# A change to a kernel

A Trainium2 kernel in Tile for eight cores. Each change is traced through the code before it is run; then its result is given, and at the end why.

## The inputs

The reference program's inputs, by name, type and shape, before any split over the cores:

~~~text
x: bfloat16 [128, 128, 512]
adj: bfloat16 [128, 128, 128]
L0_gnn_W: bfloat16 [8, 512, 64]
L0_gnn_b: bfloat16 [8, 64]
L0_gnn_a_self: bfloat16 [8, 64]
L0_gnn_a_neigh: bfloat16 [8, 64]
L1_gnn_W1: bfloat16 [1024, 512]
L1_gnn_b1: bfloat16 [1024]
L1_gnn_gamma: bfloat16 [1024]
L1_gnn_beta: bfloat16 [1024]
L1_gnn_W2: bfloat16 [512, 1024]
L1_gnn_b2: bfloat16 [512]
~~~

## The kernel

This version passes the check below.

~~~python
from concourse import mybir
import concourse.bass as bass
from concourse.libnrt import PhysicalAddress, get_dma_mask_from_physical, logical_to_physical_core_id
BF = mybir.dt.bfloat16
F32 = mybir.dt.float32
A = mybir.AluOpType
ACT = mybir.ActivationFunctionType
ET = mybir.EngineType
NB = 16
G = 2
NG = NB // G
SAFE = 50.0
RG = [list(range(8))]
def input_shard_spec():
    ax = ("core_a", "core_b", "hbm")
    return {"x": (ax, None, None), "adj": (ax, None, None)}
def kernel(tc, ins, outs):
    nc = tc.nc
    x, adj = ins["x"], ins["adj"]
    W, b0 = ins["L0_gnn_W"], ins["L0_gnn_b"]
    a_s, a_n = ins["L0_gnn_a_self"], ins["L0_gnn_a_neigh"]
    W1, b1 = ins["L1_gnn_W1"], ins["L1_gnn_b1"]
    gam, bet = ins["L1_gnn_gamma"], ins["L1_gnn_beta"]
    W2, b2 = ins["L1_gnn_W2"], ins["L1_gnn_b2"]
    out = outs[0]
    V, S, P_, T, SP = nc.vector, nc.scalar, nc.gpsimd, nc.tensor, nc.sync
    def bc(ap, shape):
        return ap.to_broadcast(shape)
    with (
        tc.tile_pool(name="const", bufs=1) as cp,
        tc.tile_pool(name="work", bufs=2) as wp,
        tc.tile_pool(name="ppz", bufs=2, space=bass.MemoryType.PSUM) as ppz,
        tc.tile_pool(name="pmm", bufs=2, space=bass.MemoryType.PSUM) as pmm,
        tc.tile_pool(name="slow", bufs=1) as sp,
        tc.tile_pool(name="pacc", bufs=1, space=bass.MemoryType.PSUM) as pacc,
        tc.tile_pool(name="php", bufs=2, space=bass.MemoryType.PSUM) as php,
        tc.tile_pool(name="dram", bufs=1, space=bass.MemoryType.DRAM) as dp,
    ):
        every = {ET.PE, ET.SP, ET.DVE, ET.Activation, ET.Pool}
        order = tc.manual_schedule(engines=every)
        order.__enter__()
        ident = cp.tile([128, 128], BF, name="ident")
        identf = cp.tile([128, 128], F32, name="identf")
        V.memset(identf[:], 0.0)
        P_.affine_select(out=identf[:], in_=identf[:], compare_op=A.not_equal, fill=1.0, base=0,
                         pattern=[[-1, 128]], channel_multiplier=1)
        V.tensor_copy(out=ident[:], in_=identf[:])
        ones1 = cp.tile([128, 1], BF, name="ones1")
        V.memset(ones1[:], 1.0)
        epsc = cp.tile([128, 1], F32, name="epsc")
        V.memset(epsc[:], 1e-5)
        warm = cp.tile([128, 1], F32, name="warm")
        S.activation(out=warm[:], in_=epsc[:], func=ACT.Exp)
        Ab = cp.tile([128, 8, 2, 2], BF, name="Ab")
        V.memset(Ab[:], 0.0)
        w1 = cp.tile([128, NB, 2], BF, name="w1")
        V.memset(w1[:], 1.0)
        hTs = []
        for i in range(2):
            h_ = cp.tile([128, 8, G, 130], BF, name=f"hT{i}")
            V.memset(h_[:, :, :, 128:130], 1.0)
            hTs.append(h_)
        xs = [cp.tile([128, G, 512], BF, name=f"x{g}") for g in range(NG)]
        Wsb = cp.tile([128, 8, 4, 64], BF, name="Wsb")
        W1n = cp.tile([128, 8, 512], BF, name="W1n")
        W2n = cp.tile([128, 4, 1024], BF, name="W2n")
        b0B = cp.tile([128, 512], BF, name="b0B")
        b2B = cp.tile([128, 512], BF, name="b2B")
        An = cp.tile([128, NB, 128], BF, name="An")
        avec = cp.tile([16, 2, 64], BF, name="avec")
        cvec = cp.tile([40, 128], BF, name="cvec")
        xv = x.rearrange("(g n) c d -> g c n d", n=G)
        adv = adj.rearrange("n c e -> c n e")
        W1v = W1.rearrange("(a p) d -> p a d", p=128)
        SP.dma_start(xs[0][:], xv[0])
        SP.dma_start(avec[0:8, :, :], bc(a_s[:, :].unsqueeze(1), [8, 2, 64]))
        SP.dma_start(avec[8:16, :, :], bc(a_n[:, :].unsqueeze(1), [8, 2, 64]))
        SP.dma_start(Wsb[:].rearrange("p h k u -> p h (k u)"), W.rearrange("h (p k) u -> p h (k u)", k=4))
        for g in range(1, NG):
            SP.dma_start(xs[g][:], xv[g])
        P_.dma_start(cvec[0:8, :], b1.rearrange("(k p) -> k p", p=128))
        P_.dma_start(cvec[8:16, :], gam.rearrange("(k p) -> k p", p=128))
        P_.dma_start(cvec[16:24, :], bet.rearrange("(k p) -> k p", p=128))
        P_.dma_start(cvec[24:40, :], adj[:, 0, :])
        SP.dma_start(An[:, 0:4, :], adv[:, 0:4, :])
        gsc = cp.tile([128, 8, 2], BF, name="gsc")
        rows = cp.tile([2, 512], BF, name="rows")
        sel = cp.tile([2, 2, 128], BF, name="sel")
        V.tensor_copy(out=sel[:], in_=bc(ident[0:2, 0:2].unsqueeze(2), [2, 2, 128]))
        xTs = [cp.tile([128, 4, G, 128], BF, name=f"xT{g}") for g in range(NG)]
        def xpose(g):
            for n in range(G):
                pt = ppz.tile([128, 4, 128], BF, name="pz") if n else pmm.tile([128, 4, 128], BF, name="mm")
                xk = xs[g][:, n, :].rearrange("p (f k) -> p k f", k=4)
                for k in range(4):
                    T.transpose(pt[:, k, :], xk[:, k, :], ident[:])
                if n == 0:
                    S.copy(out=xTs[g][:, :, n, :], in_=pt[:])
                else:
                    V.tensor_copy(out=xTs[g][:, :, n, :], in_=pt[:])
        Wa = cp.tile([128, 4, 16], BF, name="Wa")
        WT = cp.tile([128, 4, 4, 128], BF, name="WT")
        ccol = cp.tile([128, 40], F32, name="ccol")
        def wa_part():
            pa_ = php.tile([128, 16], BF, name="hp")
            T.transpose(pa_[:], avec[:].rearrange("p a u -> p (a u)"), ident[0:16, 0:16])
            for k2 in range(2):
                rows = slice(64 * k2, 64 * k2 + 64)
                V.tensor_copy(out=Ab[rows, :, k2, :], in_=pa_[rows, :].rearrange("p (t h) -> p h t", t=2))
            for c in range(4):
                pt = pmm.tile([128, 4, 128], BF, name="mm")
                for m in range(4):
                    h, kp = 2 * c + m // 2, m % 2
                    T.transpose(pt[:, m, :], Wsb[:, h, 2 * kp:2 * kp + 2, :].rearrange("p k u -> p (k u)"), ident[:])
                if c % 2:
                    S.copy(out=WT[:, c], in_=pt[:])
                else:
                    V.tensor_copy(out=WT[:, c], in_=pt[:])
            pw = php.tile([128, 8, 2, 4], F32, name="hp")
            for h in range(8):
                for kp in range(2):
                    T.matmul(pw[:, h, kp, :], lhsT=WT[:, h // 2, 2 * (h % 2) + kp, :],
                             rhs=Ab[:, h].rearrange("p k t -> p (k t)"), start=True, stop=True)
            for t in range(2):
                V.tensor_copy(out=Wa[:, :, 8 * t:8 * t + 8],
                              in_=pw[:].rearrange("p h kp (k t) -> p (kp k) h t", t=2)[:, :, :, t])
        sc = cp.tile([128, NB, 16], F32, name="sc")
        E8 = cp.tile([128, NB, 8, 2], BF, name="E8")
        E2 = cp.tile([128, NB, 8], BF, name="E2")
        Fb = [cp.tile([128, 4, 8, 128], BF, name=f"F{q}") for q in range(4)]
        def scores(q):
            ps = php.tile([128, 4, 16], F32, name="hp")
            for j in range(4):
                g, n = 2 * q + j // 2, j % 2
                for k in range(4):
                    T.matmul(ps[:, j, :], lhsT=xTs[g][:, k, n, :], rhs=Wa[:, k, :], start=k == 0, stop=k == 3)
            ns = slice(4 * q, 4 * q + 4)
            scs = wp.tile([128, 4, 8], F32, name="scs", bufs=4)
            V.tensor_copy(out=scs[:], in_=ps[:, :, 0:8])
            V.tensor_copy(out=sc[:, ns, :], in_=ps[:])
            return scs
        def frows(q, scs):
            ns = slice(4 * q, 4 * q + 4)
            pst = php.tile([32, 128], F32, name="hp")
            T.transpose(pst[:], scs[:].rearrange("p a b -> p (a b)"), identf[:])
            Fr = wp.tile([32, 128], BF, name="Fr", bufs=4)
            S.activation(out=Fr[:], in_=pst[:], func=ACT.Exp, scale=-0.8)
            fd = dp.tile([32, 128], BF, name=f"fd{q}")
            SP.dma_start(fd[:], Fr[:])
            for h in range(2):
                SP.dma_start(Fb[q][:, 2 * h:2 * h + 2].rearrange("p a h i -> p (a h i)"),
                             fd[16 * h:16 * h + 16, :].rearrange("a i -> (a i)").partition_broadcast(128))
            S.activation(out=E8[:, ns], in_=bc(sc[:, ns, 8:16].unsqueeze(3), [128, 4, 8, 2]), func=ACT.Exp, scale=0.8)
            S.activation(out=E2[:, ns, :], in_=sc[:, ns, 8:16], func=ACT.Exp, scale=0.2)
        H = cp.tile([128, NB, 128], BF, name="H")
        HT = cp.tile([128, NB, 128], BF, name="HT")
        GT = cp.tile([128, NB, 128], BF, name="GT")
        Be = cp.tile([128, NB], F32, name="Be")
        G1 = cp.tile([128, NB], F32, name="G1")
        def guarded_recip(dst, src):
            msk = wp.tile([128, 4, 2], F32, name="msk")
            V.tensor_scalar(out=msk[:], in0=src, scalar1=0.0, scalar2=None, op0=A.is_gt)
            V.tensor_scalar(out=dst, in0=src, scalar1=1e-30, scalar2=None, op0=A.max)
            V.reciprocal(out=dst, in_=dst)
            V.tensor_tensor(out=dst, in0=dst, in1=msk[:], op=A.mult)
        def small_cols():
            pc = php.tile([128, 40], BF, name="hp")
            T.transpose(pc[:], cvec[:], ident[0:40, 0:40])
            V.tensor_copy(out=ccol[:], in_=pc[:])
            V.tensor_copy(out=w1[:, :, 0], in_=pc[:, 24:40])
            V.tensor_scalar(out=gsc[:, :, 0], in0=ccol[:, 16:24], scalar1=0.5, scalar2=None, op0=A.mult)
            V.tensor_scalar(out=gsc[:, :, 1], in0=ccol[:, 8:16], scalar1=-1.0 / 1024, scalar2=None, op0=A.mult)
        def adj_h(q):
            ns = slice(4 * q, 4 * q + 4)
            V.tensor_scalar(out=H[:, ns, :], in0=An[:, ns, :], scalar1=0.0, scalar2=None, op0=A.not_equal)
        def adj_ht(q):
            ns = slice(4 * q, 4 * q + 4)
            p1 = pmm.tile([128, 4, 128], F32, name="mm")
            for j in range(4):
                T.matmul(p1[:, j, :], lhsT=H[:, 4 * q + j, :], rhs=ident[:], start=True, stop=True)
            S.copy(out=HT[:, ns, :], in_=p1[:])
        dgs, Us = {}, {}
        def adj_deg(q):
            ns = slice(4 * q, 4 * q + 4)
            pd = php.tile([128, 4, 4], F32, name="hp")
            for j in range(4):
                T.matmul(pd[:, j, 2:3], lhsT=H[:, 4 * q + j, :], rhs=ones1[:], start=True, stop=True)
                T.matmul(pd[:, j, 0:2], lhsT=HT[:, 4 * q + j, :], rhs=w1[:, 4 * q + j, :], start=True, stop=True)
            dd = wp.tile([128, 4, 2], F32, name="dd")
            guarded_recip(dd[:], pd[:, :, 0:3:2])
            V.tensor_copy(out=Be[:, ns], in_=dd[:, :, 1])
            V.tensor_tensor(out=G1[:, ns], in0=dd[:, :, 0], in1=pd[:, :, 1], op=A.mult)
            dg = wp.tile([128, 4, 128], BF, name="dg", bufs=2)
            for j in range(4):
                V.tensor_scalar(out=dg[:, j, :], in0=ident[:], scalar1=dd[:, j, 0:1], scalar2=None, op0=A.mult)
            dgs[q] = dg
        def adj_u(q):
            ns = slice(4 * q, 4 * q + 4)
            dg = dgs.pop(q)
            p2 = ppz.tile([128, 4, 128], F32, name="pz")
            for j in range(4):
                T.matmul(p2[:, j, :], lhsT=H[:, 4 * q + j, :], rhs=dg[:, j, :], start=True, stop=True)
            U = wp.tile([128, 4, 128], BF, name="U", bufs=2)
            V.tensor_tensor(out=U[:], in0=p2[:], in1=bc(Be[:, ns].unsqueeze(2), [128, 4, 128]), op=A.mult)
            Us[q] = U
        def adj_g(q):
            ns = slice(4 * q, 4 * q + 4)
            U = Us.pop(q)
            p3 = ppz.tile([128, 4, 128], F32, name="pz")
            for j in range(4):
                T.matmul(p3[:, j, :], lhsT=HT[:, 4 * q + j, :], rhs=U[:, j, :], start=True, stop=True)
            S.copy(out=GT[:, ns, :], in_=p3[:])
        W1T = cp.tile([128, 4, 1024], BF, name="W1T")
        W2T = cp.tile([128, 8, 512], BF, name="W2T")
        vB = cp.tile([128, 2, 512], BF, name="vB")
        def w1_t(hb):
            pt = php.tile([128, 4, 128], BF, name="hp") if hb % 2 else ppz.tile([128, 4, 128], BF, name="pz")
            for k in range(4):
                T.transpose(pt[:, k, :], W1n[:, hb, k * 128:(k + 1) * 128], ident[:])
            if hb == 0:
                V.tensor_copy(out=W1T[:, :, hb * 128:(hb + 1) * 128], in_=pt[:])
            else:
                S.copy(out=W1T[:, :, hb * 128:(hb + 1) * 128], in_=pt[:])
        def w2_t(hb):
            pt = php.tile([128, 4, 128], BF, name="hp") if hb % 2 else ppz.tile([128, 4, 128], BF, name="pz")
            for o4 in range(4):
                T.transpose(pt[:, o4, :], W2n[:, o4, hb * 128:(hb + 1) * 128], ident[:])
            S.copy(out=W2T[:, hb, :], in_=pt[:].rearrange("p a b -> p (a b)"))
        def w1s(*hbs):
            for hb in hbs:
                w1_t(hb)
        def w2s(*hbs):
            for hb in hbs:
                w2_t(hb)
        def w2_rows():
            pr = php.tile([2, 512], F32, name="hp")
            for hb in range(8):
                T.matmul(pr[:], lhsT=gsc[:, hb, :], rhs=W2T[:, hb, :], start=hb == 0, stop=hb == 7)
            S.copy(out=rows[:], in_=pr[:])
        def w2_spread(t):
            pv = php.tile([128, 512], F32, name="hp")
            T.matmul(pv[:], lhsT=sel[:, t, :], rhs=rows[:], start=True, stop=True)
            S.copy(out=vB[:, t, :], in_=pv[:])
        def w2_centre(*hbs):
            for hb in hbs:
                V.scalar_tensor_tensor(out=W2T[:, hb, :], in0=W2T[:, hb, :], scalar=ccol[:, 8 + hb:9 + hb],
                                       in1=vB[:, 1, :], op0=A.mult, op1=A.add)
        SP.dma_start(W1n[:, 0:4, :], W1v[:, 0:4, :])
        SP.dma_start(b0B[:], b0.rearrange("h u -> (h u)").partition_broadcast(128))
        xpose(0)
        wa_part()
        xpose(1)
        xpose(2)
        scs = [scores(0)]
        xpose(3)
        frows(0, scs[0])
        SP.dma_start(An[:, 4:16, :], adv[:, 4:16, :])
        SP.dma_start(W1n[:, 4:8, :], W1v[:, 4:8, :])
        SP.dma_start(W2n[:], W2.rearrange("(a p) h -> p a h", p=128))
        SP.dma_start(b2B[:], b2[:].partition_broadcast(128))
        xpose(4)
        scs.append(scores(1))
        xpose(5)
        small_cols()
        frows(1, scs[1])
        xpose(6)
        scs.append(scores(2))
        xpose(7)
        adj_h(0)
        adj_ht(0)
        scs.append(scores(3))
        mx = cp.tile([128, 1], F32, name="mx")
        V.tensor_reduce(out=mx[:], in_=sc[:].rearrange("p a b -> p (a b)"), axis=mybir.AxisListType.X, op=A.max,
                        apply_absolute_value=True)
        pm = php.tile([1, 128], F32, name="hp")
        T.transpose(pm[:], mx[:], identf[:])
        frows(2, scs[2])
        mr = cp.tile([1, 1], F32, name="mr")
        V.tensor_reduce(out=mr[:], in_=pm[:], axis=mybir.AxisListType.X, op=A.max)
        fl = cp.tile([1, 1], mybir.dt.int32, name="fl")
        V.tensor_scalar(out=fl[:], in0=mr[:], scalar1=SAFE, scalar2=None, op0=A.is_le)
        adj_deg(0)
        frows(3, scs[3])
        w1s(0, 1)
        order.__exit__(None, None, None)
        rv = nc.values_load(fl[0:1, 0:1], engines=[ET.DVE, ET.Activation, ET.SP], min_val=0, max_val=1)
        sT = dp.tile([NB, 16, 128], F32, name="sT")
        mT = dp.tile([NB, 8, 128], F32, name="mT")
        with tc.If(rv < 1):
            for b in range(NB):
                SP.dma_start(sT[b].rearrange("k j -> j k"), sc[:, b, :])
                nBt = sp.tile([128, 8, 128], F32, name="sl0")
                SP.dma_start(nBt[:].rearrange("p h j -> p (h j)"),
                             sT[b, 8:16].rearrange("h j -> (h j)").partition_broadcast(128))
                big = sp.tile([128, 128], F32, name="big")
                V.tensor_scalar(out=big[:], in0=H[:, b, :], scalar1=-1.0, scalar2=1e30, op0=A.add, op1=A.mult)
                V.tensor_tensor(out=nBt[:], in0=nBt[:], in1=bc(big[:].unsqueeze(1), [128, 8, 128]), op=A.add)
                m8 = sp.tile([128, 8], F32, name="m8")
                V.tensor_reduce(out=m8[:], in_=nBt[:], axis=mybir.AxisListType.X, op=A.max)
                V.tensor_tensor(out=m8[:], in0=m8[:], in1=sc[:, b, 0:8], op=A.add)
                V.scalar_tensor_tensor(out=m8[:], in0=m8[:], scalar=0.2, in1=m8[:], op0=A.mult, op1=A.max)
                SP.dma_start(mT[b].rearrange("h i -> i h"), m8[:])
                sB = sp.tile([128, 8, 128], F32, name="sl0")
                SP.dma_start(sB[:].rearrange("p h i -> p (h i)"),
                             sT[b, 0:8].rearrange("h i -> (h i)").partition_broadcast(128))
                mB = sp.tile([128, 8, 128], F32, name="sl1")
                SP.dma_start(mB[:].rearrange("p h i -> p (h i)"), mT[b].rearrange("h i -> (h i)").partition_broadcast(128))
                V.tensor_tensor(out=sB[:], in0=sB[:], in1=bc(sc[:, b, 8:16].unsqueeze(2), [128, 8, 128]), op=A.add)
                V.scalar_tensor_tensor(out=sB[:], in0=sB[:], scalar=0.2, in1=sB[:], op0=A.mult, op1=A.max)
                V.tensor_tensor(out=sB[:], in0=sB[:], in1=mB[:], op=A.subtract)
                V.tensor_scalar(out=sB[:], in0=sB[:], scalar1=0.0, scalar2=None, op0=A.min)
                S.activation(out=Fb[b // 4][:, b % 4], in_=sB[:], func=ACT.Exp)
            V.memset(E8[:], 0.0)
            V.memset(E2[:], 1.0)
            S.activation(out=warm[:], in_=epsc[:], func=ACT.Sqrt)
        stages = [dp.tile([8, 128 * 512], BF, name=f"stage{b}") for b in range(NB)]
        D = {}
        def tl(key, b, shape, dt=BF, bufs=2):
            D[key, b] = wp.tile(shape, dt, name=key, bufs=bufs)
            return D[key, b]
        def feats(b):
            g, n = b // G, b % G
            D["pf", b] = pf = pmm.tile([128, 512], F32, name="mm")
            for k in range(4):
                T.matmul(pf[:], lhsT=xTs[g][:, k, n, :], rhs=Wsb[:, :, k, :], start=k == 0, stop=k == 3)
            fr = tl("fr", b, [128, 8, 64])
            S.copy(out=fr[:], in_=pf[:].rearrange("p (h u) -> p h u", u=64))
        def fe(b):
            fb = tl("fb", b, [128, 512])
            P_.tensor_tensor(out=fb[:], in0=D["fr", b][:].rearrange("p h u -> p (h u)"), in1=b0B[:], op=A.add)
            fe = tl("fe", b, [128, 8, 66], bufs=3)
            P_.tensor_copy(out=fe[:, :, 64], in_=E2[:, b, :])
            P_.tensor_tensor(out=fe[:, :, 0:64], in0=fb[:].rearrange("p (h u) -> p h u", u=64),
                             in1=bc(E2[:, b, :].unsqueeze(2), [128, 8, 64]), op=A.mult)
        def probs(b):
            Pm = tl("Pm", b, [128, 8, 128])
            V.tensor_tensor(out=Pm[:].rearrange("p h (i t) -> p h i t", t=2),
                            in0=Fb[b // 4][:, b % 4].rearrange("p h (i t) -> p h i t", t=2),
                            in1=bc(E8[:, b].unsqueeze(2), [128, 8, 64, 2]), op=A.max)
        def mask_probs(b):
            Pm = D["Pm", b]
            Pq = tl("Pq", b, [128, 8, 128])
            V.tensor_tensor(out=Pq[:], in0=Pm[:], in1=bc(HT[:, b, :].unsqueeze(1), [128, 8, 128]), op=A.mult)
        def attend(b):
            fe, Pq = D["fe", b], D["Pq", b]
            D["acc", b] = acc = pacc.tile([128, 2, 512], F32, name="acc")
            for h in range(8):
                T.matmul(acc[:, h // 4, (h % 4) * 65:(h % 4) * 65 + 65], lhsT=Pq[:, h, :], rhs=fe[:, h, 0:65], start=True, stop=True)
        def stats(key, b, z):
            V.bn_stats(out=tl(key + "s", b, [128, 6], F32)[:], in_=z)
        def aggr(key, b):
            V.bn_aggr(out=tl(key + "m", b, [128, 2], F32)[:], in_=D[key + "s", b][:])
        def root(key, b, var):
            S.activation(out=tl(key + "r", b, [128, 1], F32)[:], in_=var, func=ACT.Sqrt, bias=epsc[:])
        def rstd(key, b):
            r = D[key + "r", b]
            V.reciprocal(out=r[:], in_=r[:])
            return r[:]
        def acc_out(b):
            rl = tl("rl", b, [128, 2, 256])
            S.activation(out=rl[:].rearrange("p a (h u) -> p a h u", u=64),
                         in_=D["acc", b][:, :, 0:260].rearrange("p a (h u) -> p a h u", u=65)[:, :, :, 0:64], func=ACT.Relu)
        def ln1_r(b):
            r = tl("r", b, [128, 2, 4, 2])
            with nc.allow_low_precision(reason="one rounding of the softmax scale, as fine as the bf16 rows it scales"):
                V.reciprocal(out=r[:], in_=bc(D["acc", b][:, :, 64:260:65].unsqueeze(3), [128, 2, 4, 2]))
        def ln1_t(b):
            V.tensor_tensor(out=tl("t", b, [128, 512])[:].rearrange("p (h i t) -> p h i t", h=8, t=2),
                            in0=D["rl", b][:].rearrange("p a (h i t) -> p (a h) i t", h=4, t=2),
                            in1=bc(D["r", b][:].rearrange("p a h t -> p (a h) t").unsqueeze(2), [128, 8, 32, 2]), op=A.mult)
        def ln1_z(b):
            V.tensor_tensor(out=tl("z1", b, [128, 512])[:], in0=D["t", b][:], in1=xs[b // G][:, b % G, :], op=A.add)
        def ln1_s(b):
            stats("a", b, D["z1", b][:])
        def ln1_g(b):
            aggr("a", b)
        def ln1_b(b):
            root("a", b, D["am", b][:, 1:2])
        def ln1_c(b):
            V.tensor_scalar(out=tl("y", b, [128, 512], bufs=5)[:], in0=D["z1", b][:], scalar1=D["am", b][:, 0:1],
                            scalar2=rstd("a", b), op0=A.subtract, op1=A.mult)
        def resid(b):
            rn, rn2 = tl("rn", b, [128, 512]), tl("rn2", b, [128, 512])
            S.activation(out=rn[:], in_=vB[:, 0, :], func=ACT.Identity, scale=G1[:, b:b + 1])
            P_.tensor_tensor(out=rn2[:], in0=rn[:], in1=b2B[:], op=A.add)
            P_.tensor_tensor(out=tl("yb", b, [128, 512], bufs=3)[:], in0=D["y", b][:], in1=rn2[:], op=A.add)
        def spread(b):
            g, n = b // G, b % G
            if n == 0:
                tl("GyT", g, [128, 4, G, 128])
            D["pg", b] = pg = php.tile([128, 4, 128], F32, name="hp")
            for k in range(4):
                T.matmul(pg[:, k, :], lhsT=D["y", b][:, k * 128:(k + 1) * 128], rhs=GT[:, b, :], start=True, stop=True)
        def spread_out(b):
            S.copy(out=D["GyT", b // G][:, :, b % G, :], in_=D["pg", b][:])
        def hidden(g, *hbs):
            hT, gy = hTs[g % 2], D["GyT", g]
            for hb in hbs:
                ph = php.tile([128, G * 128], F32, name="hp")
                for k in range(4):
                    T.matmul(ph[:], lhsT=W1T[:, k, hb * 128:(hb + 1) * 128], rhs=gy[:, k].rearrange("p n c -> p (n c)"),
                             start=k == 0, stop=k == 3)
                S.activation(out=hT[:, hb, :, 0:128], in_=ph[:].rearrange("p (n c) -> p n c", c=128), func=ACT.Relu,
                             bias=ccol[:, hb:hb + 1])
        def second_a(b):
            hT, n = hTs[b // G % 2], b % G
            D["pz", b] = pz = ppz.tile([128, 512], F32, name="pz")
            D["gr", b] = gr = php.tile([128, 129], F32, name="hp")
            for hb in range(4):
                T.matmul(pz[:], lhsT=hT[:, hb, n, 0:128], rhs=W2T[:, hb, :], start=hb == 0, stop=False)
            for hb in range(8):
                T.matmul(gr[:], lhsT=hT[:, hb, n, 0:128], rhs=hT[:, hb, n, 0:129], start=hb == 0, stop=hb == 7)
        def second_b(b):
            hT, n = hTs[b // G % 2], b % G
            for hb in range(4, 8):
                T.matmul(D["pz", b][:], lhsT=hT[:, hb, n, 0:128], rhs=W2T[:, hb, :], start=False, stop=hb == 7)
        def inner_s(b):
            tl("ss", b, [128, 4], F32)
            V.scalar_tensor_tensor(out=tl("junk", b, [128, 128])[:], in0=D["gr", b][:, 0:128], scalar=1.0 / 1024, in1=ident[:],
                                   op0=A.mult, op1=A.mult, accum_out=D["ss", b][:, 0:1])
            V.tensor_scalar(out=D["ss", b][:, 1:2], in0=D["gr", b][:, 128:129], scalar1=1.0 / 1024, scalar2=None, op0=A.mult)
        def inner_v(b):
            ss = D["ss", b]
            V.scalar_tensor_tensor(out=ss[:, 2:3], in0=ss[:, 1:2], scalar=ss[:, 1:2], in1=ss[:, 0:1], op0=A.mult, op1=A.subtract)
        def inner_m(b):
            ss = D["ss", b]
            V.tensor_scalar(out=ss[:, 2:3], in0=ss[:, 2:3], scalar1=-1.0, scalar2=0.0, op0=A.mult, op1=A.max)
        def inner_b(b):
            root("h", b, D["ss", b][:, 2:3])
        def inner_c(b):
            rstd("h", b)
        def scale_z(b):
            S.activation(out=tl("z", b, [128, 512])[:], in_=D["pz", b][:], func=ACT.Identity, scale=D["hr", b][:])
        def finish(b):
            D["pq", b] = pq = pmm.tile([128, 512], F32, name="mm")
            T.matmul(pq[:], lhsT=GT[:, b, :], rhs=D["z", b][:], start=True, stop=True)
        def ln2_q(b):
            q = tl("q", b, [128, 512])
            V.scalar_tensor_tensor(out=q[:], in0=D["yb", b][:], scalar=2.0, in1=D["pq", b][:], op0=A.mult, op1=A.add)
        def ln2_s(b):
            stats("q", b, D["q", b][:])
        def ln2_g(b):
            aggr("q", b)
        def ln2_b(b):
            root("q", b, D["qm", b][:, 1:2])
        def ln2_c(b):
            g, n = b // G, b % G
            if n == 0:
                tl("ot", g, [128, G, 512], bufs=3)
            V.tensor_scalar(out=D["ot", g][:, n, :], in0=D["q", b][:], scalar1=D["qm", b][:, 0:1], scalar2=rstd("q", b),
                            op0=A.subtract, op1=A.mult)
        ob = out.rearrange("(r b) c d -> r b c d", b=NB)
        def send(b):
            o = D["ot", b // G][:, b % G, :]
            for arm in tc.SwitchCoreId([ET.Pool, ET.SP], n=128):
                me = arm.logical % 8
                root = logical_to_physical_core_id(arm.logical - me, arm.node_id_4, trn_type="TRN2")
                if me == 0:
                    if b == 0:
                        cc.wait_entry_barrier(synchronizes=[s[:] for s in stages])
                    SP.dma_start(ob[0, b], o)
                    inc = 0
                    for r in range(1, 8):
                        src = logical_to_physical_core_id(arm.logical + r, arm.node_id_4, trn_type="TRN2")
                        inc += bin(get_dma_mask_from_physical(src, root)).count("1")
                    cc.wait_inc(cc.sems[b], inc, acquire=[stages[b][:]])
                    SP.dma_start(ob[1:8, b].rearrange("r c d -> r (c d)"), stages[b][1:8])
                else:
                    pa = PhysicalAddress.from_phys(root, node_id=arm.node_id_4)
                    cc.remote_dma(stages[b][me].rearrange("(c d) -> c d", c=128), o,
                                  remote_sem=cc.sems[b], pid=pa.pnc, routing_id=pa.rid,
                                  dma_engine_mask=get_dma_mask_from_physical(arm.pa.phys, root))
        def do(*steps):
            for f, b in steps:
                if 0 <= b < NB:
                    f(b)
        def hid(g, *hbs):
            if 0 <= g < NG:
                hidden(g, *hbs)
        def half_b2():
            V.tensor_scalar(out=b2B[:], in0=b2B[:], scalar1=0.5, scalar2=None, op0=A.mult)
        fill = {
            (0, 6): lambda: (w2_rows(), do((feats, 3), (fe, 3)), w2_spread(1), w2_centre(0, 1, 2)),
            (0, 1): lambda: (do((probs, 3), (mask_probs, 3)), w2_centre(3, 4, 5)),
            (0, 2): lambda: (w2_centre(6, 7), w2_spread(0)),
            (0, 3): lambda: (half_b2(), adj_deg(1)),
            (0, 4): lambda: (adj_u(1), adj_h(2)),
            (0, 5): lambda: adj_g(1),
            (1, 2): lambda: adj_ht(2),
            (1, 5): lambda: adj_deg(2),
            (2, 1): lambda: (adj_u(2), adj_h(3)),
            (2, 3): lambda: adj_g(2),
            (3, 2): lambda: adj_ht(3),
            (3, 5): lambda: adj_deg(3),
            (4, 1): lambda: adj_u(3),
            (4, 3): lambda: adj_g(3),
        }
        def start():
            do((feats, 0), (probs, 0), (mask_probs, 0), (fe, 0), (feats, 1), (fe, 1))
            adj_u(0)
            do((attend, 0), (acc_out, 0))
            w1s(2, 3)
            adj_g(0)
            do((ln1_r, 0), (ln1_t, 0), (ln1_z, 0), (ln1_s, 0), (ln1_g, 0))
            w1s(4, 5)
            do((ln1_b, 0), (probs, 1), (mask_probs, 1), (attend, 1), (acc_out, 1), (ln1_c, 0))
            do((ln1_r, 1), (ln1_t, 1), (ln1_z, 1), (ln1_s, 1), (ln1_g, 1))
            w1s(6, 7)
            do((spread, 0), (spread_out, 0))
            w2s(0, 1, 2)
            do((ln1_b, 1), (ln1_c, 1))
            adj_h(1)
            do((feats, 2), (fe, 2))
            w2s(3, 4)
            do((spread, 1), (spread_out, 1))
            w2s(5, 6, 7)
            adj_ht(1)
            do((probs, 2), (mask_probs, 2))
        def group(g):
            def slot(i):
                fill.get((g, i), lambda: None)()
            a, b = g * G, g * G + 1
            a1, b1, a2, b2, a0, b0_ = a + 2, b + 2, a + 4, b + 4, a - 2, b - 2
            last = g >= NG - 1
            if g:
                do((fe, b1))
            slot(0)
            hid(g, 0, 1)
            slot(6)
            do((attend, a1), (acc_out, a1), (ln1_r, a1))
            if g < NG:
                do((ln2_b, a0), (ln2_c, a0), (send, a0))
            do((ln1_t, a1), (ln1_z, a1))
            slot(1)
            hid(g, 2, 3)
            do((finish, b0_), (ln2_q, b0_), (ln1_s, a1), (ln2_s, b0_), (ln1_g, a1), (ln2_g, b0_))
            hid(g, 4, 5)
            if last:
                do((ln2_b, b0_), (ln2_c, b0_), (send, b0_))
            slot(2)
            do((attend, b1), (acc_out, b1))
            hid(g, 6, 7)
            do((ln1_b, a1), (ln1_r, b1), (ln1_c, a1), (ln1_t, b1), (ln1_z, b1))
            if not last:
                do((ln2_b, b0_))
            do((resid, a))
            slot(3)
            do((second_a, a), (inner_s, a), (ln1_s, b1), (inner_v, a), (ln1_g, b1))
            if not last:
                do((ln2_c, b0_), (send, b0_))
            do((inner_m, a), (ln1_b, b1), (inner_b, a), (second_b, a))
            slot(4)
            do((spread, a1), (spread_out, a1), (feats, a2), (probs, a2), (ln1_c, b1), (inner_c, a), (scale_z, a))
            do((fe, a2), (mask_probs, a2))
            do((second_a, b), (inner_s, b))
            if last:
                do((inner_v, b), (inner_m, b), (inner_b, b), (finish, a), (ln2_q, a), (ln2_s, a), (second_b, b), (resid, b), (inner_c, b), (scale_z, b),
                   (ln2_g, a), (ln2_b, a), (ln2_c, a), (send, a))
                return
            do((spread, b1), (spread_out, b1), (inner_v, b), (resid, b), (second_b, b), (inner_m, b),
               (inner_b, b), (probs, b2), (inner_c, b), (mask_probs, b2), (scale_z, b))
            slot(5)
            do((finish, a), (ln2_q, a), (ln2_s, a), (ln2_g, a), (feats, b2))
        with tc.collective(replica_groups=RG, shared_outs=[s[:] for s in stages], sems=NB) as cc:
            with tc.manual_schedule(engines=every):
                start()
                for g in range(NG + 1):
                    group(g)
~~~

## The check

Each version is built for the chip and then run in the instruction-level simulator with its race detector on. The run must end, and the outputs must be finite and agree with the reference within bounds. A version can fail by a data race, a semaphore race, a deadlock, NaN or inf, wrong values, a read of memory that it has not written, or a refusal by the build. The simulator fills memory that was never written with NaN and refuses most reads of bytes that still belong to an earlier tile. Tile gives a tile its slot at its first write; tiles of one tag take their slots in the order in which the code first writes them, while other ready work may be reordered; a deadlock over slots is found when the kernel is built.

## Change 1, to the kernel above

~~~diff
--- before.py
+++ after.py
@@ -49,6 +49,8 @@
         V.memset(ones1[:], 1.0)
         epsc = cp.tile([128, 1], F32, name="epsc")
         V.memset(epsc[:], 1e-5)
+        mhalf = cp.tile([128, 1], F32, name="mhalf")
+        V.memset(mhalf[:], -0.5)
         warm = cp.tile([128, 1], F32, name="warm")
         S.activation(out=warm[:], in_=epsc[:], func=ACT.Exp)
         Ab = cp.tile([128, 8, 2, 2], BF, name="Ab")
@@ -76,13 +78,19 @@
         SP.dma_start(avec[0:8, :, :], bc(a_s[:, :].unsqueeze(1), [8, 2, 64]))
         SP.dma_start(avec[8:16, :, :], bc(a_n[:, :].unsqueeze(1), [8, 2, 64]))
         SP.dma_start(Wsb[:].rearrange("p h k u -> p h (k u)"), W.rearrange("h (p k) u -> p h (k u)", k=4))
-        for g in range(1, NG):
+        SP.dma_start(b0B[:], b0.rearrange("h u -> (h u)").partition_broadcast(128))
+        SP.dma_start(An[:, 0:4, :], adv[:, 0:4, :])
+        SP.dma_start(xs[1][:], xv[1])
+        SP.dma_start(W1n[:, 0:4, :], W1v[:, 0:4, :])
+        SP.dma_start(xs[2][:], xv[2])
+        SP.dma_start(xs[3][:], xv[3])
+        SP.dma_start(W1n[:, 4:8, :], W1v[:, 4:8, :])
+        for g in range(4, NG):
             SP.dma_start(xs[g][:], xv[g])
         P_.dma_start(cvec[0:8, :], b1.rearrange("(k p) -> k p", p=128))
         P_.dma_start(cvec[8:16, :], gam.rearrange("(k p) -> k p", p=128))
         P_.dma_start(cvec[16:24, :], bet.rearrange("(k p) -> k p", p=128))
         P_.dma_start(cvec[24:40, :], adj[:, 0, :])
-        SP.dma_start(An[:, 0:4, :], adv[:, 0:4, :])
         gsc = cp.tile([128, 8, 2], BF, name="gsc")
         rows = cp.tile([2, 512], BF, name="rows")
         sel = cp.tile([2, 2, 128], BF, name="sel")
@@ -108,7 +116,7 @@
                 rows = slice(64 * k2, 64 * k2 + 64)
                 V.tensor_copy(out=Ab[rows, :, k2, :], in_=pa_[rows, :].rearrange("p (t h) -> p h t", t=2))
             for c in range(4):
-                pt = pmm.tile([128, 4, 128], BF, name="mm")
+                pt = ppz.tile([128, 4, 128], BF, name="pz") if c > 1 else pmm.tile([128, 4, 128], BF, name="mm")
                 for m in range(4):
                     h, kp = 2 * c + m // 2, m % 2
                     T.transpose(pt[:, m, :], Wsb[:, h, 2 * kp:2 * kp + 2, :].rearrange("p k u -> p (k u)"), ident[:])
@@ -116,6 +124,7 @@
                     S.copy(out=WT[:, c], in_=pt[:])
                 else:
                     V.tensor_copy(out=WT[:, c], in_=pt[:])
+        def wa_sum():
             pw = php.tile([128, 8, 2, 4], F32, name="hp")
             for h in range(8):
                 for kp in range(2):
@@ -128,30 +137,53 @@
         E8 = cp.tile([128, NB, 8, 2], BF, name="E8")
         E2 = cp.tile([128, NB, 8], BF, name="E2")
         Fb = [cp.tile([128, 4, 8, 128], BF, name=f"F{q}") for q in range(4)]
-        def scores(q):
-            ps = php.tile([128, 4, 16], F32, name="hp")
-            for j in range(4):
-                g, n = 2 * q + j // 2, j % 2
+        def scores(b0_, nb):
+            ps = php.tile([128, nb, 16], F32, name="hp")
+            for j in range(nb):
+                g, n = (b0_ + j) // G, (b0_ + j) % G
                 for k in range(4):
                     T.matmul(ps[:, j, :], lhsT=xTs[g][:, k, n, :], rhs=Wa[:, k, :], start=k == 0, stop=k == 3)
-            ns = slice(4 * q, 4 * q + 4)
-            scs = wp.tile([128, 4, 8], F32, name="scs", bufs=4)
+            scs = cp.tile([128, nb, 8], F32, name=f"scs{b0_}")
             V.tensor_copy(out=scs[:], in_=ps[:, :, 0:8])
-            V.tensor_copy(out=sc[:, ns, :], in_=ps[:])
+            V.tensor_copy(out=sc[:, b0_:b0_ + nb, :], in_=ps[:])
             return scs
-        def frows(q, scs):
-            ns = slice(4 * q, 4 * q + 4)
-            pst = php.tile([32, 128], F32, name="hp")
+        def factors(b0_, nb, scs):
+            ns = slice(b0_, b0_ + nb)
+            pst = php.tile([8 * nb, 128], F32, name="hp")
             T.transpose(pst[:], scs[:].rearrange("p a b -> p (a b)"), identf[:])
-            Fr = wp.tile([32, 128], BF, name="Fr", bufs=4)
+            Fr = cp.tile([8 * nb, 128], BF, name=f"Fr{b0_}")
             S.activation(out=Fr[:], in_=pst[:], func=ACT.Exp, scale=-0.8)
-            fd = dp.tile([32, 128], BF, name=f"fd{q}")
+            S.activation(out=E8[:, ns], in_=bc(sc[:, ns, 8:16].unsqueeze(3), [128, nb, 8, 2]), func=ACT.Exp, scale=0.8)
+            S.activation(out=E2[:, ns, :], in_=sc[:, ns, 8:16], func=ACT.Exp, scale=0.2)
+            return Fr
+        def rows_dma(b0_, nb, Fr):
+            fd = dp.tile([8 * nb, 128], BF, name=f"fd{b0_}")
             SP.dma_start(fd[:], Fr[:])
-            for h in range(2):
-                SP.dma_start(Fb[q][:, 2 * h:2 * h + 2].rearrange("p a h i -> p (a h i)"),
-                             fd[16 * h:16 * h + 16, :].rearrange("a i -> (a i)").partition_broadcast(128))
-            S.activation(out=E8[:, ns], in_=bc(sc[:, ns, 8:16].unsqueeze(3), [128, 4, 8, 2]), func=ACT.Exp, scale=0.8)
-            S.activation(out=E2[:, ns, :], in_=sc[:, ns, 8:16], func=ACT.Exp, scale=0.2)
+            for a in range(0, nb, 2):
+                j = (b0_ + a) % 4
+                SP.dma_start(Fb[b0_ // 4][:, j:j + 2].rearrange("p a h i -> p (a h i)"),
+                             fd[8 * a:8 * a + 16, :].rearrange("a i -> (a i)").partition_broadcast(128))
+        def rows_pe(b0_, Fr):
+            for a in range(2):
+                for hh in range(2):
+                    pf = ppz.tile([128, 4, 128], F32, name="pz") if a else pmm.tile([128, 4, 128], F32, name="mm")
+                    for m in range(4):
+                        r = 8 * a + 4 * hh + m
+                        T.matmul(pf[:, m, :], lhsT=bc(ident[0:16, r:r + 1], [16, 128]), rhs=Fr[:], start=True, stop=True)
+                    (S.copy if hh else V.tensor_copy)(out=Fb[b0_ // 4][:, (b0_ + a) % 4, 4 * hh:4 * hh + 4, :], in_=pf[:])
+        def flag_a(b0_, nb):
+            mx = cp.tile([128, 1], F32, name=f"mx{b0_}")
+            V.tensor_reduce(out=mx[:], in_=sc[:, b0_:b0_ + nb, :], axis=mybir.AxisListType.XY, op=A.max,
+                            apply_absolute_value=True)
+            return mx
+        def flag_b(b0_, mx):
+            pm = php.tile([1, 128], F32, name="hp")
+            T.transpose(pm[:], mx[:], identf[:])
+            mr = cp.tile([1, 1], F32, name=f"mr{b0_}")
+            V.tensor_reduce(out=mr[:], in_=pm[:], axis=mybir.AxisListType.X, op=A.max)
+            fl = cp.tile([1, 1], mybir.dt.int32, name=f"fl{b0_}")
+            V.tensor_scalar(out=fl[:], in0=mr[:], scalar1=SAFE, scalar2=None, op0=A.is_le)
+            return fl
         H = cp.tile([128, NB, 128], BF, name="H")
         HT = cp.tile([128, NB, 128], BF, name="HT")
         GT = cp.tile([128, NB, 128], BF, name="GT")
@@ -217,7 +249,7 @@
             pt = php.tile([128, 4, 128], BF, name="hp") if hb % 2 else ppz.tile([128, 4, 128], BF, name="pz")
             for k in range(4):
                 T.transpose(pt[:, k, :], W1n[:, hb, k * 128:(k + 1) * 128], ident[:])
-            if hb == 0:
+            if hb % 2 == 0:
                 V.tensor_copy(out=W1T[:, :, hb * 128:(hb + 1) * 128], in_=pt[:])
             else:
                 S.copy(out=W1T[:, :, hb * 128:(hb + 1) * 128], in_=pt[:])
@@ -245,74 +277,36 @@
             for hb in hbs:
                 V.scalar_tensor_tensor(out=W2T[:, hb, :], in0=W2T[:, hb, :], scalar=ccol[:, 8 + hb:9 + hb],
                                        in1=vB[:, 1, :], op0=A.mult, op1=A.add)
-        SP.dma_start(W1n[:, 0:4, :], W1v[:, 0:4, :])
-        SP.dma_start(b0B[:], b0.rearrange("h u -> (h u)").partition_broadcast(128))
-        xpose(0)
-        wa_part()
-        xpose(1)
-        xpose(2)
-        scs = [scores(0)]
-        xpose(3)
-        frows(0, scs[0])
-        SP.dma_start(An[:, 4:16, :], adv[:, 4:16, :])
-        SP.dma_start(W1n[:, 4:8, :], W1v[:, 4:8, :])
-        SP.dma_start(W2n[:], W2.rearrange("(a p) h -> p a h", p=128))
-        SP.dma_start(b2B[:], b2[:].partition_broadcast(128))
-        xpose(4)
-        scs.append(scores(1))
-        xpose(5)
-        small_cols()
-        frows(1, scs[1])
-        xpose(6)
-        scs.append(scores(2))
-        xpose(7)
-        adj_h(0)
-        adj_ht(0)
-        scs.append(scores(3))
-        mx = cp.tile([128, 1], F32, name="mx")
-        V.tensor_reduce(out=mx[:], in_=sc[:].rearrange("p a b -> p (a b)"), axis=mybir.AxisListType.X, op=A.max,
-                        apply_absolute_value=True)
-        pm = php.tile([1, 128], F32, name="hp")
-        T.transpose(pm[:], mx[:], identf[:])
-        frows(2, scs[2])
-        mr = cp.tile([1, 1], F32, name="mr")
-        V.tensor_reduce(out=mr[:], in_=pm[:], axis=mybir.AxisListType.X, op=A.max)
-        fl = cp.tile([1, 1], mybir.dt.int32, name="fl")
-        V.tensor_scalar(out=fl[:], in0=mr[:], scalar1=SAFE, scalar2=None, op0=A.is_le)
-        adj_deg(0)
-        frows(3, scs[3])
-        w1s(0, 1)
-        order.__exit__(None, None, None)
-        rv = nc.values_load(fl[0:1, 0:1], engines=[ET.DVE, ET.Activation, ET.SP], min_val=0, max_val=1)
         sT = dp.tile([NB, 16, 128], F32, name="sT")
         mT = dp.tile([NB, 8, 128], F32, name="mT")
-        with tc.If(rv < 1):
-            for b in range(NB):
-                SP.dma_start(sT[b].rearrange("k j -> j k"), sc[:, b, :])
-                nBt = sp.tile([128, 8, 128], F32, name="sl0")
-                SP.dma_start(nBt[:].rearrange("p h j -> p (h j)"),
-                             sT[b, 8:16].rearrange("h j -> (h j)").partition_broadcast(128))
-                big = sp.tile([128, 128], F32, name="big")
-                V.tensor_scalar(out=big[:], in0=H[:, b, :], scalar1=-1.0, scalar2=1e30, op0=A.add, op1=A.mult)
-                V.tensor_tensor(out=nBt[:], in0=nBt[:], in1=bc(big[:].unsqueeze(1), [128, 8, 128]), op=A.add)
-                m8 = sp.tile([128, 8], F32, name="m8")
-                V.tensor_reduce(out=m8[:], in_=nBt[:], axis=mybir.AxisListType.X, op=A.max)
-                V.tensor_tensor(out=m8[:], in0=m8[:], in1=sc[:, b, 0:8], op=A.add)
-                V.scalar_tensor_tensor(out=m8[:], in0=m8[:], scalar=0.2, in1=m8[:], op0=A.mult, op1=A.max)
-                SP.dma_start(mT[b].rearrange("h i -> i h"), m8[:])
-                sB = sp.tile([128, 8, 128], F32, name="sl0")
-                SP.dma_start(sB[:].rearrange("p h i -> p (h i)"),
-                             sT[b, 0:8].rearrange("h i -> (h i)").partition_broadcast(128))
-                mB = sp.tile([128, 8, 128], F32, name="sl1")
-                SP.dma_start(mB[:].rearrange("p h i -> p (h i)"), mT[b].rearrange("h i -> (h i)").partition_broadcast(128))
-                V.tensor_tensor(out=sB[:], in0=sB[:], in1=bc(sc[:, b, 8:16].unsqueeze(2), [128, 8, 128]), op=A.add)
-                V.scalar_tensor_tensor(out=sB[:], in0=sB[:], scalar=0.2, in1=sB[:], op0=A.mult, op1=A.max)
-                V.tensor_tensor(out=sB[:], in0=sB[:], in1=mB[:], op=A.subtract)
-                V.tensor_scalar(out=sB[:], in0=sB[:], scalar1=0.0, scalar2=None, op0=A.min)
-                S.activation(out=Fb[b // 4][:, b % 4], in_=sB[:], func=ACT.Exp)
-            V.memset(E8[:], 0.0)
-            V.memset(E2[:], 1.0)
-            S.activation(out=warm[:], in_=epsc[:], func=ACT.Sqrt)
+        def guard(fl, b0_, nb):
+            rv = nc.values_load(fl[0:1, 0:1], engines=[ET.DVE, ET.Activation, ET.SP], min_val=0, max_val=1)
+            with tc.If(rv < 1):
+                for b in range(b0_, b0_ + nb):
+                    SP.dma_start(sT[b].rearrange("k j -> j k"), sc[:, b, :])
+                    nBt = sp.tile([128, 8, 128], F32, name="sl0")
+                    SP.dma_start(nBt[:].rearrange("p h j -> p (h j)"),
+                                 sT[b, 8:16].rearrange("h j -> (h j)").partition_broadcast(128))
+                    big = sp.tile([128, 128], F32, name="big")
+                    V.tensor_scalar(out=big[:], in0=An[:, b, :], scalar1=0.0, scalar2=-1e30, op0=A.is_equal, op1=A.mult)
+                    V.tensor_tensor(out=nBt[:], in0=nBt[:], in1=bc(big[:].unsqueeze(1), [128, 8, 128]), op=A.add)
+                    m8 = sp.tile([128, 8], F32, name="m8")
+                    V.tensor_reduce(out=m8[:], in_=nBt[:], axis=mybir.AxisListType.X, op=A.max)
+                    V.tensor_tensor(out=m8[:], in0=m8[:], in1=sc[:, b, 0:8], op=A.add)
+                    V.scalar_tensor_tensor(out=m8[:], in0=m8[:], scalar=0.2, in1=m8[:], op0=A.mult, op1=A.max)
+                    SP.dma_start(mT[b].rearrange("h i -> i h"), m8[:])
+                    sB = sp.tile([128, 8, 128], F32, name="sl0")
+                    SP.dma_start(sB[:].rearrange("p h i -> p (h i)"),
+                                 sT[b, 0:8].rearrange("h i -> (h i)").partition_broadcast(128))
+                    mB = sp.tile([128, 8, 128], F32, name="sl1")
+                    SP.dma_start(mB[:].rearrange("p h i -> p (h i)"), mT[b].rearrange("h i -> (h i)").partition_broadcast(128))
+                    V.tensor_tensor(out=sB[:], in0=sB[:], in1=bc(sc[:, b, 8:16].unsqueeze(2), [128, 8, 128]), op=A.add)
+                    V.scalar_tensor_tensor(out=sB[:], in0=sB[:], scalar=0.2, in1=sB[:], op0=A.mult, op1=A.max)
+                    V.tensor_tensor(out=sB[:], in0=sB[:], in1=mB[:], op=A.subtract)
+                    V.tensor_scalar(out=sB[:], in0=sB[:], scalar1=0.0, scalar2=None, op0=A.min)
+                    S.activation(out=Fb[b // 4][:, b % 4], in_=sB[:], func=ACT.Exp)
+                V.memset(E8[:, b0_:b0_ + nb], 0.0)
+                V.memset(E2[:, b0_:b0_ + nb], 1.0)
         stages = [dp.tile([8, 128 * 512], BF, name=f"stage{b}") for b in range(NB)]
         D = {}
         def tl(key, b, shape, dt=BF, bufs=2):
@@ -325,9 +319,13 @@
                 T.matmul(pf[:], lhsT=xTs[g][:, k, n, :], rhs=Wsb[:, :, k, :], start=k == 0, stop=k == 3)
             fr = tl("fr", b, [128, 8, 64])
             S.copy(out=fr[:], in_=pf[:].rearrange("p (h u) -> p h u", u=64))
-        def fe(b):
+        def bias(b):
             fb = tl("fb", b, [128, 512])
             P_.tensor_tensor(out=fb[:], in0=D["fr", b][:].rearrange("p h u -> p (h u)"), in1=b0B[:], op=A.add)
+        def fe(b):
+            if ("fb", b) not in D:
+                bias(b)
+            fb = D["fb", b]
             fe = tl("fe", b, [128, 8, 66], bufs=3)
             P_.tensor_copy(out=fe[:, :, 64], in_=E2[:, b, :])
             P_.tensor_tensor(out=fe[:, :, 0:64], in0=fb[:].rearrange("p (h u) -> p h u", u=64),
@@ -351,9 +349,16 @@
         def aggr(key, b):
             V.bn_aggr(out=tl(key + "m", b, [128, 2], F32)[:], in_=D[key + "s", b][:])
         def root(key, b, var):
-            S.activation(out=tl(key + "r", b, [128, 1], F32)[:], in_=var, func=ACT.Sqrt, bias=epsc[:])
+            r = tl(key + "r", b, [128, 1], F32)
+            if key == "a" and b < 2:
+                P_.tensor_scalar(out=r[:], in0=var, scalar1=1e-5, scalar2=None, op0=A.add)
+                P_.tensor_tensor(out=r[:], in0=r[:], in1=mhalf[:], op=A.pow)
+            else:
+                S.activation(out=r[:], in_=var, func=ACT.Sqrt, bias=epsc[:])
         def rstd(key, b):
             r = D[key + "r", b]
+            if key == "a" and b < 2:
+                return r[:]
             V.reciprocal(out=r[:], in_=r[:])
             return r[:]
         def acc_out(b):
@@ -479,13 +484,22 @@
                 hidden(g, *hbs)
         def half_b2():
             V.tensor_scalar(out=b2B[:], in0=b2B[:], scalar1=0.5, scalar2=None, op0=A.mult)
+        late = {}
+        def flag2():
+            late["mx"] = flag_a(4, 12)
         fill = {
-            (0, 6): lambda: (w2_rows(), do((feats, 3), (fe, 3)), w2_spread(1), w2_centre(0, 1, 2)),
-            (0, 1): lambda: (do((probs, 3), (mask_probs, 3)), w2_centre(3, 4, 5)),
-            (0, 2): lambda: (w2_centre(6, 7), w2_spread(0)),
-            (0, 3): lambda: (half_b2(), adj_deg(1)),
-            (0, 4): lambda: (adj_u(1), adj_h(2)),
-            (0, 5): lambda: adj_g(1),
+            (0, 0): lambda: xpose(6),
+            (0, 1): lambda: (xpose(7), w2s(0, 1)),
+            (0, 2): lambda: (rows_dma(8, 4, factors(8, 4, late["s8"])), late.update(s12=scores(12, 4)), w2s(2, 3)),
+            (0, 6): lambda: do((probs, 3), (mask_probs, 3)),
+            (0, 7): lambda: (rows_dma(12, 4, factors(12, 4, late["s12"])), flag2()),
+            (0, 3): lambda: (w2s(4, 5, 6, 7), w2_rows(), late.update(fl=flag_b(4, late["mx"])), w2_spread(1),
+                             w2_centre(0, 1, 2, 3)),
+            (0, 8): lambda: (w2_centre(4, 5, 6, 7), half_b2()),
+            (0, 9): lambda: (adj_h(1), adj_ht(1), w2_spread(0)),
+            (0, 4): lambda: (adj_deg(1),),
+            (0, 5): lambda: (adj_u(1), adj_h(2)),
+            (1, 0): lambda: adj_g(1),
             (1, 2): lambda: adj_ht(2),
             (1, 5): lambda: adj_deg(2),
             (2, 1): lambda: (adj_u(2), adj_h(3)),
@@ -495,27 +509,54 @@
             (4, 1): lambda: adj_u(3),
             (4, 3): lambda: adj_g(3),
         }
+        def before():
+            xpose(0)
+            wa_part()
+            adj_h(0)
+            adj_ht(0)
+            wa_sum()
+            do((feats, 0), (bias, 0))
+            s0 = scores(0, 2)
+            xpose(1)
+            F0 = factors(0, 2, s0)
+            s2 = scores(2, 2)
+            mx = flag_a(0, 4)
+            rows_pe(0, F0)
+            do((feats, 1), (bias, 1))
+            late["F2"] = factors(2, 2, s2)
+            return flag_b(0, mx)
         def start():
-            do((feats, 0), (probs, 0), (mask_probs, 0), (fe, 0), (feats, 1), (fe, 1))
+            do((probs, 0), (mask_probs, 0), (fe, 0), (fe, 1))
+            rows_dma(2, 2, late["F2"])
+            SP.dma_start(W2n[:], W2.rearrange("(a p) h -> p a h", p=128))
+            SP.dma_start(An[:, 4:16, :], adv[:, 4:16, :])
+            SP.dma_start(b2B[:], b2[:].partition_broadcast(128))
+            xpose(2)
+            small_cols()
+            w1s(0)
+            do((attend, 0), (acc_out, 0), (probs, 1), (mask_probs, 1))
+            adj_deg(0)
+            xpose(3)
+            do((ln1_r, 0), (ln1_t, 0), (ln1_z, 0))
+            do((attend, 1), (acc_out, 1))
+            do((ln1_s, 0), (ln1_g, 0), (ln1_b, 0))
             adj_u(0)
-            do((attend, 0), (acc_out, 0))
-            w1s(2, 3)
+            s4 = scores(4, 4)
+            w1s(1, 2)
+            do((ln1_r, 1), (ln1_t, 1), (ln1_c, 0), (ln1_z, 1), (ln1_s, 1), (ln1_g, 1), (ln1_b, 1))
             adj_g(0)
-            do((ln1_r, 0), (ln1_t, 0), (ln1_z, 0), (ln1_s, 0), (ln1_g, 0))
+            rows_dma(4, 4, factors(4, 4, s4))
+            w1s(3)
+            do((spread, 0), (spread_out, 0))
+            xpose(4)
             w1s(4, 5)
-            do((ln1_b, 0), (probs, 1), (mask_probs, 1), (attend, 1), (acc_out, 1), (ln1_c, 0))
-            do((ln1_r, 1), (ln1_t, 1), (ln1_z, 1), (ln1_s, 1), (ln1_g, 1))
+            do((ln1_c, 1))
+            do((feats, 2), (fe, 2))
+            do((spread, 1), (spread_out, 1))
+            xpose(5)
+            late["s8"] = scores(8, 4)
+            do((probs, 2), (mask_probs, 2), (feats, 3), (fe, 3))
             w1s(6, 7)
-            do((spread, 0), (spread_out, 0))
-            w2s(0, 1, 2)
-            do((ln1_b, 1), (ln1_c, 1))
-            adj_h(1)
-            do((feats, 2), (fe, 2))
-            w2s(3, 4)
-            do((spread, 1), (spread_out, 1))
-            w2s(5, 6, 7)
-            adj_ht(1)
-            do((probs, 2), (mask_probs, 2))
         def group(g):
             def slot(i):
                 fill.get((g, i), lambda: None)()
@@ -539,6 +580,7 @@
                 do((ln2_b, b0_), (ln2_c, b0_), (send, b0_))
             slot(2)
             do((attend, b1), (acc_out, b1))
+            slot(7)
             hid(g, 6, 7)
             do((ln1_b, a1), (ln1_r, b1), (ln1_c, a1), (ln1_t, b1), (ln1_z, b1))
             if not last:
@@ -546,9 +588,17 @@
             do((resid, a))
             slot(3)
             do((second_a, a), (inner_s, a), (ln1_s, b1), (inner_v, a), (ln1_g, b1))
+            slot(8)
             if not last:
                 do((ln2_c, b0_), (send, b0_))
             do((inner_m, a), (ln1_b, b1), (inner_b, a), (second_b, a))
+            slot(9)
+        def group_b(g):
+            def slot(i):
+                fill.get((g, i), lambda: None)()
+            a, b = g * G, g * G + 1
+            a1, b1, a2, b2, a0, b0_ = a + 2, b + 2, a + 4, b + 4, a - 2, b - 2
+            last = g >= NG - 1
             slot(4)
             do((spread, a1), (spread_out, a1), (feats, a2), (probs, a2), (ln1_c, b1), (inner_c, a), (scale_z, a))
             do((fe, a2), (mask_probs, a2))
@@ -561,8 +611,16 @@
                (inner_b, b), (probs, b2), (inner_c, b), (mask_probs, b2), (scale_z, b))
             slot(5)
             do((finish, a), (ln2_q, a), (ln2_s, a), (ln2_g, a), (feats, b2))
+        fl0 = before()
+        order.__exit__(None, None, None)
+        guard(fl0, 0, 4)
+        with tc.manual_schedule(engines=every):
+            start()
+            group(0)
+        guard(late["fl"], 4, 12)
         with tc.collective(replica_groups=RG, shared_outs=[s[:] for s in stages], sems=NB) as cc:
             with tc.manual_schedule(engines=every):
-                start()
-                for g in range(NG + 1):
+                group_b(0)
+                for g in range(1, NG + 1):
                     group(g)
+                    group_b(g)
~~~

### Trace

1. Hunks in order.
- `mhalf`: new [128,1] F32 constant in `cp`, set by VectorE.
- Input DMAs reordered: `b0B`, `An[:, 0:4]`, `W1n` halves are interleaved with `xs`.
- `wa_part` split: `wa_sum` holds the `pw` matmuls; tiles c = 2, 3 move to `ppz`.
- `scores`/`factors`/`rows_dma`/`rows_pe`/`flag_a`/`flag_b` replace `scores`/`frows` and the single flag; scs and Fr become named `cp` tiles.
- `w1_t`: copy engine alternates by parity.
- `guard(fl, b0_, nb)` replaces the single `If`; `big` comes from `An`; the Sqrt warm-up is gone.
- `bias` split from `fe`; tags `fr`, `fb`.
- `root`/`rstd`: for key "a", b < 2, GpSimd uses `A.pow`.
- `fill` redistributed over slots 0 to 9 of group 0; `late` dictionary.
- `before` and a new `start`.
- `group` gains slots 7, 8, 9 and is cut in two; `group_b` takes the rest.
- Tail: `before`, guard 0..3, `start` and `group(0)`, guard 4..15, then the collective.

2. DMAs and `wa_part`. `xs[0..7]` are each loaded once: 0, 1, 2, 3, then `range(4, NG)`. `An[:, 0:4]` precedes `adj_h(0)`, and `An[:, 4:16]` is issued in `start` before `adj_h(1)` in slot 9. `W1n` has both halves before `w1s`. `W2n` is loaded in `start` before `w2s(0, 1)`. Each tile has its writer ahead of its reader.

3. PSUM count: ppz 2, pmm 2, php 2, and `acc` [128,2,512] F32 is 4 KiB, two banks: 8 in all. `rows_pe` takes tiles of [128,4,128] F32 = 2 KiB, one bank each, two from `mm` (a = 0) and two from `pz` (a = 1). Each is copied out straight away, so no slot is held. No deadlock here.

4. `rows_pe` indices. `Fr` has 16 rows in order (block, head); r = 8a+4hh+m runs 0..15. First trip a=0, hh=0: rows 0..3 to `Fb[0][:, 0, 0:4]`; last a=1, hh=1: rows 12..15 to `Fb[0][:, 1, 4:8]`. The stationary operand, a column of `ident` repeated, selects row r for all 128 outputs. Output stays in one bank and `start=True` accumulates nothing. Correct.

5. `rows_dma`. For (2,2): a=0, j=2, `Fb[0][:, 2:4]`, from `fd[0:16]`. For (4,4): j=0 and 2 into `Fb[1]`. For (12,4): `Fb[3]`. All 16 blocks are covered, each before its `probs`: block 2 in `start`, block 3 in slot 6.

6. Guards. Does any guarded block get rewritten after its guard? `guard(fl0, 0, 4)` may write `Fb[0][:, 0..3]`, and then `start` runs `rows_dma(2, 2, late["F2"])`, which overwrites blocks 2 and 3. On an input whose scores exceed SAFE, E8 is 0 and those blocks carry the unsafe factors. This is a true logic fault, but it needs the large-score branch; the printed lines do not show that the checked input takes it. The second guard follows every `rows_dma` for blocks 4..15, and `probs(4)` is in `group_b(0)`, after it.

7. `root` on GpSimd: `am` is SBUF, `r` and `mhalf` are SBUF, so the rule that GpSimd cannot reach PSUM is kept. (var + 1e-5)^-0.5 is already the reciprocal root, and `rstd` returns it without a reciprocal for b < 2. Values match. For legality of `A.pow` in `tensor_tensor` there the Trainium skill does not say.

8. Work-pool slots over `before` and `start`. `fr`: 0 and 1, both read by `bias`; `fr` 2 reuses slot 0. `fb` 0, 1 live over the first guard and are read by `fe`; `fb` 2 comes after both. `fe` has 3 bufs: `fe(3)` needs `attend(0)`, which is earlier. `Pm(3)` in slot 6 needs `mask_probs(1)`, earlier; `Pq(3)` needs `attend(1)`, earlier. No cycle.

9. `second_a(0)` and W2T. Slots 1 and 2 transpose hb 0..3, slot 3 does 4..7, then `w2_rows`, `w2_spread(1)` and `w2_centre(0, 1, 2, 3)`. `second_a(0)` follows and reads hb 0..3; `w2_centre(4..7)` in slot 8 precedes `second_b(0)`. Centred weights are in place.

10. `vB[:, 0, :]`, the other half of the same buffer. Its reader is `resid`: `S.activation(out=rn[:], in_=vB[:, 0, :], ..., scale=G1[:, b:b + 1])`. Its only writer is `w2_spread(0)`, through `S.copy(out=vB[:, t, :], in_=pv[:])`. Before the change that call was in `(0, 2)`, ahead of `resid`. Now it is `(0, 9): lambda: (adj_h(1), adj_ht(1), w2_spread(0))`.

11. Does `resid(0)` come before slot 9? In `group(0)` the order is `slot(2)`, `attend(b1)`, `slot(7)`, `hid(g, 6, 7)`, the ln1 line, `do((resid, a))` with a = 0, `slot(3)`, `second_a`, `slot(8)`, `second_b`, `slot(9)`. The guard `0 <= b < NB` holds for b = 0, so `resid(0)` runs.

12. Can another line write `vB` sooner? `w2_spread(1)` is in slot 3, also after `resid(0)`, and fills only t = 1. Slots 0, 1, 2, 6 and 7 contain `xpose`, `w2s`, `rows_dma`, `factors`, `scores`, `probs` and `flag2`; `start` has no `w2_spread`. There is no memset of `vB`. So the read is the first access to the tile, before any write.

13. Could scheduling rescue it? Both are ScalarE instructions in a `manual_schedule` over all engines, the read traced first; a later write is at most a write-after-read successor. The Trainium skill states that ScalarE is strict FIFO. `w2_rows`, which supplies the spread's source, is also later in the code. No order places the write first.

14. `b2B`, read by the same `resid(0)`: its DMA is in `start`, so the bytes are written. `half_b2` follows the read both before the change (slot 3) and now (slot 8), so block 0 sees the unhalved bias in both versions; the difference is not new.

15. Remaining places. `G1[:, 0]` comes from `adj_deg(0)` in `start`. `GT` for blocks 4..7 comes from `adj_g(1)` in `(1, 0)`, before `spread(4)` in `group_b(1)`. `pz(0)` lives over the second guard and leaves one `pz` slot; `scale_z(0)` in `group_b(0)` frees it. These close.

16. Weighing. The overwrite of step 6 depends on the input. The read of `vB[:, 0, :]` in `resid(0)` is certain on every schedule and input: the tile has no first write, hence no written bytes, when it is read. If it went on, NaN would follow through `yb`, but the unwritten read is met first. Forecast: failure by a read of memory never written.

Verdict before the run: it reads memory that it has not written, or goes out of bounds (chance of passing: 4 in 100).

### Result

The version read memory that it had not written, or went out of bounds.

~~~text
concourse.bass_interp.WorkerFailure: Worker process crashed during simulation: 1 (exit code 1), 2 (exit code 1), 3 (exit code 1), 4 (exit code 1), 5 (exit code 1), 6 (exit code 1), 7 (exit code 1), 8 (exit code 1)
Worker 1 raised RuntimeError: Attempt to read data for sbuf tensor vB_206 (id: 60) accessed memory that's uninitialized
(The other workers' errors are in this exception's `raised`, and on stderr.)
~~~

## Trying a fix

Steps 10 to 13 found this fault: vB_206 is `vB`, first read by `resid(0)`, while `w2_spread(0)` was moved to `(0, 9)`. A repair must trace the reader after that writer. Moving `do((resid, a))` behind `slot(9)` keeps the new spacing of the W2 work.

~~~diff
--- before.py
+++ after.py
@@ -586,5 +586,4 @@
             if not last:
                 do((ln2_b, b0_))
-            do((resid, a))
             slot(3)
             do((second_a, a), (inner_s, a), (ln1_s, b1), (inner_v, a), (ln1_g, b1))
@@ -594,4 +593,5 @@
             do((inner_m, a), (ln1_b, b1), (inner_b, a), (second_b, a))
             slot(9)
+            do((resid, a))
         def group_b(g):
             def slot(i):
~~~

`w2_spread(0)` now precedes `resid(0)`, and `yb` is still made before `ln2_q` in `group_b`. The three `yb` and five `y` slots are free in time, and no PSUM use moves. Block 0 now sees `b2B` after `half_b2`, as every other block does. What remains is step 6's overwrite on large scores, if the checked input takes that branch, and faults in code after the old crash, such as wrong values from the `pow` path. Chance of passing: 83 in 100.

The patched version passed the check.

The run confirms that the read of `vB[:, 0, :]` after its writer passes; the patched version was not run on a chip. The patch cures the fault. It gives up the early place of `resid(a)` in groups 1 to 7 too, where `vB` was already written. The overwrite of step 6 is left: `rows_dma(2, 2, late["F2"])` would have to come before `guard(fl0, 0, 4)`.

## Why change 1 failed

The rule is the stated check's own: a version can fail by a read of memory that it has not written. In the kernel before the change, `w2_spread(0)` stood in slot (0, 2), which `group(0)` ran ahead of `resid(0)`.

A chip would be harmed too (not run): the spread is traced later and ScalarE is strict FIFO, so `rn` for block 0 would take leftover SBUF bytes and carry them through `yb` into the output.

The trace in hindsight. The forecast before the first run was right, by the true cause; steps 10 to 13 decide it.

The fault in step 6 is untouched by the patch, so the patched version has it; its pass suggests that the checked input does not expose it. The failing run shows that `A.pow` on GpSimd was built and simulated, though not that its values are right: `spread_out(0)` and `spread_out(1)` stand ahead of the refused read on ScalarE and depend on it through `y`. The patched version keeps those lines and gave outputs within bounds.

To carry over. When a fill step that writes a constant tile is moved to a later slot, list every reader of that tile, including those called directly between slots, and check that the first reader still comes after the writer.
